# A change to a kernel

A Trainium2 kernel in raw Bass. Each change is traced through the code before it is run; then its result is given, and at the end why.

## The inputs

From the reference program:

~~~python
kernel_name = 'mk_sandwich_d1_jaxref_r8_84cd4a'
~~~

The reference program's inputs, by name, type and shape:

~~~text
L0_attn_x: float32 [8, 512, 128]
L0_attn_norm_g: float32 [128]
L0_attn_norm_b: float32 [128]
L0_attn_Wq: float32 [128, 1024]
L0_attn_Wkv: float32 [128, 2048]
L0_attn_q_scale: float32 [64]
L0_attn_k_scale: float32 [64]
L0_attn_null_kv: float32 [16, 4, 64]
L0_attn_Wout: float32 [1024, 128]
L0_ffn_weight: float32 [128, 128]
L0_ffn_bias: float32 [128]
~~~

## The kernel

This version passes the check below. Parts that the changes do not touch are left out, as marked.

~~~python
from contextlib import ExitStack
import concourse.bass as bass
from concourse import mybir
F32 = mybir.dt.float32
F32R = mybir.dt.float32r
ALU = mybir.AluOpType
ACT = mybir.ActivationFunctionType
AX = mybir.AxisListType
B, N, DIM = 8, 512, 128
H, DH, NNULL = 16, 64, 2
PAIRS = H // 2
TT = N // 128
# ... lines 13 to 22 left out
EPS = 1e-5
# ... lines 24 to 69 left out
class Body:
    def __init__(self, b, first=False, last=False):
        self.b, self.first, self.last = b, first, last
# ... lines 73 to 80 left out
    def _at(self, bank, key):
        if key in self.uses[bank]:
            return self.start[bank] + self.uses[bank].index(key)
        before = self.before[bank]
        return self.start[bank] - (len(before) - before.index((key[0], key[1] + self.shift)))
    def w(self, *key):
        bank = next(i for i, uses in enumerate(self.uses) if key in uses)
# ... lines 88 to 90 left out
    def late(self, u):
        return self.start[1] + sum(len(slot(LATE, s, self.first, self.last)) for s in range(u))
    def n(self, *key):
        return self._at(TURN, key)
    def place(self, table, u):
        return slot(table, u, self.first, self.last)
    def closing(self, u):
        return END_FIRST.get(u, []) if self.first else []
    def ahead(self, v):
        return v < PAIRS or not self.last
    def behind(self, v):
        return v >= 0 or not self.first
    def pair(self, v):
        return self.b * PAIRS + v
class Prologue(Body):
    def __init__(self):
        self.b, self.first, self.last = -1, False, False
# ... lines 108 to 110 left out
class Tail(Body):
    def __init__(self):
        last = Body(B - 1, last=True)
        self.b, self.first, self.last = B - 1, False, True
        self.uses, self.before, self.shift = USES_TAIL, last.uses, 0
        self.start = [s + len(u) for s, u in zip(last.start, last.uses)]
def every_batch(eng, prologue, body, tail):
    prologue(Prologue())
    body(Body(0, first=True))
    with eng.Fori(1, B - 1) as b:
        body(Body(b))
    body(Body(B - 1, last=True))
    tail(Tail())
def wait_apart(eng, sem, value, carrier):
# ... lines 125 to 132 stand in the diff
    maxima = nc.dram_tensor("maxima", (B * PAIRS, 2, N), F32, kind="Internal").ap()
    v_ends = nc.dram_tensor("v_ends", (B, NNULL, H * DH), F32, kind="Internal").ap()
    with ExitStack() as ctx:
        def sb(name, shape, dt=F32):
            return ctx.enter_context(nc.sbuf_tensor(name, shape, dt))
        def split(name, shape):
            return [sb(f"{name}_{part}", shape, F32R) for part in ("hi", "lo")]
        def psum(name, shape):
            return ctx.enter_context(nc.psum_tensor(name, shape, F32))
        def sem(name):
            return ctx.enter_context(nc.semaphore(name))
# ... lines 144 to 149 stand in the diff
        wf_sb, wdT = sb("wf_sb", [128, 128]), sb("wdT", [128, 128])
        bias_sb = sb("bias_sb", [128, DIM])
        g_sb, b_sb = sb("g_sb", [128, 1]), sb("b_sb", [128, 1])
        qs_sb, ks_sb, qk_scale = sb("qs_sb", [128, 1]), sb("ks_sb", [128, 1]), sb("qk_scale", [128, 1])
        null_k, null_sq = sb("null_k", [128, PAIRS, NNULL]), sb("null_sq", [128, PAIRS, NNULL])
        null_r = sb("null_r", [128, PAIRS, NNULL])
        null_v = sb("null_v", [128, H * DH])
        x_in = sb("x_in", [128, TT, DIM])
        x1 = sb("x1", [128, TT, DIM])
# ... lines 159 to 172 stand in the diff
        q_hi, q_lo = [[sb(f"q_{part}{s}", [128, N], F32R) for s in range(2)] for part in ("hi", "lo")]
        k_rows = sb("k_rows", [128, PAIRS * KEYS], F32R)
        q_rows = [sb(f"q_rows{s}", [128, N], F32R) for s in range(2)]
        v_sb = sb("v_sb", [128, KT, H * DH])
        r_s = sb("r_s", [128, N])
        sq = sb("sq", [128, 2, N])
        ss, ln_ss, r_tok = sb("ss", [128, 4 * TT]), sb("ln_ss", [128, 4 * TT]), sb("r_tok", [128, 4 * TT])
        qn, kn = [sb(name, [128, TT, 256]) for name in ("qn", "kn")]
        probs_sb = [sb(f"probs{s}", [128, 2, PW]) for s in range(2)]
        probs = [[t[:, h, :] for h in range(2)] for t in probs_sb]
        added = [[sb(f"added{s}{h}", [128, QN[1]]) for h in range(2)] for s in range(2)]
        heads = sb("heads", [128, PAIRS, N])
        w_in = heads[:, 0:6, :].rearrange("p (w a) n -> p w (a n)", w=3)
        y_sb, u_sb, tmp = (sb(n, [128, TT, DIM]) for n in ("y_sb", "u_sb", "tmp"))
        amax, scl, rscl = sb("amax", [128, TT * 4]), sb("scl", [128, TT * 4]), sb("rscl", [128, TT * 4])
        g_x, g_s, g_h, g_y = (sb(n, [128, N]) for n in ("g_x", "g_s", "g_h", "g_y"))
        scale_rows, large = sb("scale_rows", [1, 2 * DH]), sb("large", [1, 1])
        is_large = sb("is_large", [1, 1], mybir.dt.int32)
        def flat(t):
            return t[:].rearrange("p t d -> p (t d)")
        wd_sb, xd, xdT, xnT_f, out_sb = g_y[:, 0:128], g_y[:], flat(u_sb), flat(tmp), g_s
        ps_scores = psum("ps_scores", [128, 4, 512])
# ... lines 195 to 199 left out
        x_loaded, x1_loaded, out_stored = sem("x_loaded"), sem("x1_loaded"), sem("out_stored")
# ... lines 201 to 214 left out
        weighted, headed = sem("weighted"), sem("headed")
        y_summed = sem("y_summed")
        step = sem("step")
        var_ready, rstd_ready, var_ln = sem("var_ready"), sem("rstd_ready"), sem("var_ln")
        fvar_ready, frstd_ready, fvar_ln = sem("fvar_ready"), sem("frstd_ready"), sem("fvar_ln")
        normed = sem("normed")
# ... lines 221 to 230 stand in the diff
        pool_waited, dve_waited = sem("pool_waited"), sem("dve_waited")
        scales_in, found, large_found = sem("scales_in"), sem("found"), sem("large_found")
        s_dist_in, s_loaded, s_step = sem("s_dist_in"), sem("s_loaded"), sem("s_step")
        s_var, s_rstd, s_turn, s_turned = sem("s_var"), sem("s_rstd"), sem("s_turn"), sem("s_turned")
        s_features, s_projected = sem("s_features"), sem("s_projected")
# ... lines 236 to 238 left out
        s_x, s_xT, s_xnT = x1, flat(u_sb), flat(y_sb)
        s_wq, s_wk = g_x[:, 0:128], g_x[:, 128:256]
        s_q, s_k = probs[0][0][:, 0:N], probs[0][1][:, 0:N + NNULL]
        s_qr, s_kr = probs[1][0][:, 0:N], probs[1][1][:, 0:N + NNULL]
        s_dist, s_biased = v_sb[:, 0, 0:DIST], v_sb[:, 1, 0:N + NNULL]
        s_slopes, s_max, s_neg = amax[:, 0:2], scl[:, 0:2 * TT], rscl[:, 0:2 * TT]
        S_LOADS = 8
        S_ROUNDS = B * PAIRS
        S_STEPS = 31
        def each_pair(eng, one):
            with eng.Fori(0, B) as b:
# ... lines 250 to 258 left out
        HALF = [slice(0, DH), slice(DH, 128)]
        BIAS = [slice(0, PAD + 1), slice(DH, DH + PAD + 1)]
        block = ctx.enter_context(nc.Block())
        @block.sync
        def _(sp):
# ... lines 264 to 267 left out
            for i, t in enumerate((q_scale, k_scale)):
                sp.dma_start(scale_rows[:, DH * i:DH * i + DH], t.rearrange("(a n) -> a n", a=1)).then_inc(scales_in, 16)
            sp.dma_start(x_in[:], one(x_t, 0)).then_inc(x_loaded, 16)
# ... lines 271 to 279 left out
            for b in range(B):
                sp.dma_start(x_ends[NNULL * b:NNULL * b + NNULL, :], x[b, N - NNULL:N, :]).then_inc(ends_in, 16)
            sp.dma_start(w_in[:, 2, :], wkv[:, 1024:2048]).then_inc(weights_in[2], 16)
            sp.dma_start(wf_sb[:], weight).then_inc(late_in, 16)
            sp.dma_start(bias_sb[:], bias.partition_broadcast(128)).then_inc(late_in, 16)
# ... lines 285 to 288 left out
            def search():
                nulls = null_kv.rearrange("h c (d a) -> h c d a", a=1)
                sp.dma_start(s_dist, c_dist).then_inc(s_dist_in, 16)
                def one_pair(b, u, i):
# ... lines 293 to 295 left out
                    for half in range(2):
                        for n in range(NNULL):
                            src = nulls[bass.ds(u * 2 + half, 1), 2 * n].rearrange("h d a -> (h d) a")
# ... lines 299 to 302 left out
                    for half in range(2):
                        sp.dma_start(maxima[bass.ds(i, 1), half].rearrange("a (t p) -> p (a t)", p=128),
                                     s_neg[:, TT * half:TT * half + TT], allow_slow_non_contiguous=True).then_inc(s_stored, 16)
# ... lines 306 to 308 left out
            def store(b):
                sp.dma_start(one(out_t, b), out_sb[:].rearrange("p (t d) -> p t d", d=DIM)).then_inc(out_stored, 16)
            def store_ends(c, k):
                n, bank = c.w("e", k)
                sp.wait_ge(work_evacuated[bank], n + 1)
                cols = slice(512 * k, 512 * k + 512)
                sp.dma_start(v_ends.rearrange("b n d -> (b n) d")[:, cols], v_sb[0:ENDS, KT - 1, cols]) \
                    .then_inc(v_ends_out[k], 16)
            def load_ends(c, b, k):
                sp.wait_ge(weighted, c.pair(0) + 4 if k == 0 else c.pair(0))
                sp.wait_ge(v_ends_out[k], 16)
                cols = slice(512 * k, 512 * k + 512)
                sp.dma_start(v_sb[0:NNULL, KT - 1, cols], v_ends[bass.ds(b, 1), :, cols].rearrange("b n d -> (b n) d")) \
                    .then_inc(v_ends_in[k], 16)
            def load_x1(b):
                sp.dma_start(x1[:], one(x_t, b)).then_inc(x1_loaded, 16)
            def prologue(c):
                load_x1(0)
            def body(c):
                if not c.first:
                    load_ends(c, c.b, 1)
                if not c.last:
                    sp.wait_ge(normed, c.b * 2 + 1)
                    sp.dma_start(x_in[:], one(x_t, c.b + 1)).then_inc(x_loaded, 16)
# ... lines 333 to 340 left out
            def tail(c):
                for k in range(2):
                    sp.wait_ge(out_ready, B + k)
                    sp.dma_start(out_t[B - 1, :, 2 * k:2 * k + 2, :],
                                 out_sb[:, 256 * k:256 * k + 256].rearrange("p (t d) -> p t d", d=DIM)).then_inc(out_stored, 16)
                sp.wait_ge(out_stored, 16 * (B + 1))
# ... lines 347 to 352 stand in the diff
                    pool.dma_start(null_k[HALF[half], :, n], null4[0, half, n], allow_slow_non_contiguous=True) \
                        .then_inc(null_in, 16)
            pool.memset(null_v[:], 0.0).then_inc(cleared, 1)
            for t in [t[:] for t in xlnT]:
                pool.memset(t[:, 0:NNULL].bitcast(F32), 0.0)
# ... lines 358 to 360 left out
            for s, loaded in enumerate((rows_in, rows_late)):
                pairs = slice(0, 2) if s == 0 else slice(2, PAIRS)
# ... lines 363 to 366 left out
            def mask(c, u, j):
                for half in range(2):
# ... lines 369 to 373 left out
                    for kt in CHUNKS[j]:
                        if kt > 0:
                            width = min(128, QN[kt])
                            tk = p[:, PCOL[kt]:PCOL[kt] + width]
                            last = pool.affine_select(out=tk, in_=tk, compare_op=ALU.is_ge, fill=0.0,
                                                      base=0, pattern=[[1, width]], channel_multiplier=-1)
                    if j == 1:
                        last.then_inc(masked_early, 1)
                    if j == NC - 1:
                        last.then_inc(masked, 1)
            def add_first(c, u):
                if c.behind(u - 2):
                    pool.wait_ge(work_filled[TURN], c.n("sum", u - 2) + 1)
                for half in range(2):
                    p, a = probs[u % 2][half], added[u % 2][half]
                    pool.wait_ge(masked_early, c.pair(u) * 2 + half + 1)
                    pool.tensor_tensor(a[:], p[:, Q0[1]:N], p[:, PCOL[1]:PCOL[1] + QN[1]], ALU.add).then_inc(adding, 1)
            def add_rest(c, u):
                for half in range(2):
                    p, a = probs[u % 2][half], added[u % 2][half]
                    pool.wait_ge(masked, c.pair(u) * 2 + half + 1)
                    for kt in range(2, KT):
                        at = Q0[kt] - Q0[1]
                        pool.wait_ge(adding, c.pair(u) * 6 + half * 2 + kt)
# ... lines 398 to 404 left out
            def set_rows(c, v):
                if not isinstance(c, Prologue):
                    wait_apart(pool, scored, (c.pair(v) - 1) * 2 * NC, pool_waited)
                with pool.If(large_flag > 0):
                    for half in range(2):
                        row = DH * half + MAX_ROW
                        pool.dma_start(q_rows[v % 2][row:row + 1, :], maxima[bass.ds(c.pair(v), 1), half]).then_inc(max_in, 16)
                    wait_apart(pool, max_in, c.pair(v) * 32 + 32, pool_waited)
# ... lines 413 to 430 left out
        def _(act):
            act.preload_act_table_set("natural_log_exp_and_others")
            def search():
                def one_pair(b, u, i):
                    for k in range(2):
                        act.wait_ge(s_var, i * 2 + k + 1)
                        act.activation(lnv[:], var[:], ACT.Ln).then_inc(s_ln, 1)
                        act.wait_ge(s_ln, i * 3 + k + 1)
                        act.activation(rstd[:], lnv[:], ACT.Exp, scale=-0.5).then_inc(s_rstd, 1)
# ... lines 440 to 442 left out
                    act.activation(s_kr[:, 0:NNULL], ps_work[:, 0, 0:NNULL], ACT.Ln).then_inc(s_ln, 1)
                    act.wait_ge(s_ln, i * 3 + 3)
                    act.activation(s_qr, s_qr, ACT.Exp, scale=-0.5)
                    act.activation(s_kr, s_kr, ACT.Exp, scale=-0.5).then_inc(s_roots, 1)
                each_pair(act, one_pair)
            if_large(act, search)
            def exps(c, u, j):
# ... lines 450 to 454 left out
                act.activation(probs_sb[v % 2][:, :, p0:p0 + CW[j]], ps_scores[:, k % 4:k % 4 + 2, 0:CW[j]], ACT.Exp) \
                    .then_inc(exped, 2)
            def squares(c, u):
                if isinstance(c, Prologue) and u > 5:
                    act.wait_ge(early_filled, u - 5)
                    act.wait_ge(reduced, u - 5)
                    src = ps_scores[:, 2 * (u - 6):2 * (u - 6) + 2, :]
                else:
                    act.wait_ge(work_filled[0], c.tok(u) + 1)
                    src = ps_work[:, 0:2, :]
                act.activation(sq[:], src, ACT.Square).then_inc(squared, 1)
            def roots(c, u):
                act.wait_ge(reduced, c.pair(u) + 4)
                act.activation(ln_ss[:], ss[:], ACT.Ln).then_inc(ss_ln, 1)
                act.wait_ge(ss_ln, c.pair(u) + 4)
                act.activation(r_tok[:], ln_ss[:], ACT.Exp, scale=-0.5).then_inc(rooted, 1)
            def root_sum(c, v):
                n = c.n("sum", v)
                act.wait_ge(work_filled[TURN], n + 1)
                act.activation(r_s[:], ps_work[:, TURN, :], ACT.Ln).then_inc(work_evacuated[TURN], 1)
                act.wait_ge(work_evacuated[TURN], n + 1)
                act.activation(r_s[:], r_s[:], ACT.Exp, scale=-1.0).then_inc(root_ready, 1)
            def high_q(c, v):
                n, bank = c.w("qT", v)
                act.wait_ge(work_filled[bank], n + 1)
                if not isinstance(c, Prologue):
                    act.wait_ge(scored, (c.pair(v) - 1) * 2 * NC)
                act.activation(q_hi[v % 2][:], ps_work[:, bank, :], ACT.Copy, scale=qk_scale[:, 0:1]).then_inc(q_high, 1)
            def high_k(c, v):
                n, bank = c.w("kT", v)
# ... lines 485 to 492 stand in the diff
                n, bank = c.w("xT", k)
                act.wait_ge(work_filled[bank], n + 1)
                if k == 0:
                    act.activation(xlnT[0][:, NNULL:NNULL + N], ps_work[:, bank, :], ACT.Copy).then_inc(x_high[0], 1)
                else:
                    act.activation(xnT_f, ps_work[:, bank, :], ACT.Identity, bias=b_sb[:, 0:1], scale=g_sb[:, 0:1]) \
                        .then_inc(work_evacuated[bank], 1)
                    act.wait_ge(work_evacuated[bank], n + 1)
                    act.activation(xnT[0][:], xnT_f, ACT.Copy).then_inc(x_high[1], 1)
            def evacuate_work(c, uses):
                for what, t in uses:
                    if what == "xT":
                        high_x(c, t)
                    if on_scalar(what, t):
                        n, bank = c.w(what, t)
                        cols = slice(512, 1024) if what == "v1" else slice(0, 512)
                        act.wait_ge(work_filled[bank], n + 1)
                        if what == "e":
                            act.wait_ge(v_ends_cleared, 1)
                            act.activation(v_sb[0:ENDS, KT - 1, 512 * t:512 * t + 512], ps_work[0:ENDS, bank, :], ACT.Copy) \
                                .then_inc(work_evacuated[bank], 1)
                            continue
                        act.activation(v_sb[:, t, cols], ps_work[:, bank, :], ACT.Copy).then_inc(work_evacuated[bank], 1)
            def split_weights(k, parts):
# ... lines 517 to 531 stand in the diff
                high_k(c, PAIRS)
                act.wait_ge(null_ready, 2)
                act.activation(null_r[:], null_sq[:], ACT.Ln).then_inc(null_ln, 1)
                act.wait_ge(null_ln, 1)
                act.activation(null_r[:], null_r[:], ACT.Exp, scale=-0.5).then_inc(null_r_ready, 1)
                roots(c, 6)
# ... lines 538 to 544 left out
                act.activation(endsT[0][:], ps_heads[:, AT_ENDS], ACT.Copy).then_inc(ends_high, 1)
                act.wait_ge(late_in, 16 * N_LATE)
            def body(c):
                for u in STEPS:
# ... lines 549 to 552 left out
                    if c.ahead(group_of(u)[1]):
                        squares(c, u)
                    exps(c, u, 0)
                    if c.ahead(u + 2):
                        high_k(c, u + 2)
# ... lines 558 to 564 stand in the diff
                    if c.behind(u - 1):
                        root_sum(c, u - 1)
                    evacuate_work(c, c.place(MIDDLE, u))
# ... lines 568 to 583 stand in the diff
            def search():
                def one_pair(b, u, i):
                    pe.wait_ge(s_turn, i + 1)
                    for k, src in enumerate((xln, xn)):
                        for t in range(TT):
                            mm = pe.transpose(ps_work[:, k, 128 * t:128 * t + 128], src[:, t, :], ident[:])
# ... lines 590 to 595 left out
                    pe.matmul(ps_heads[:], ones2[:], s_kr[:, NNULL:NNULL + N], start=True, stop=True)
                    pe.matmul(ps_work[:, 0, 0:NNULL], ones2[:], s_kr[:, 0:NNULL], start=True, stop=True).then_inc(s_summed, 1)
                    pe.wait_ge(s_operands, i + 1)
                    for half in range(2):
                        for t in range(TT):
                            n = half * TT + t
                            if n > 1:
                                pe.wait_ge(s_read, i * 2 * TT + n - 1)
                            q = s_q[HALF[half], 128 * t:128 * t + 128]
                            at = 2 * (n % 2)
                            pe.matmul(ps_scores[:, at, :], q, s_k[HALF[half], 0:N], start=True, stop=True)
                            pe.matmul(ps_scores[:, at + 1, 0:NNULL], q, s_k[HALF[half], N:N + NNULL],
# ... lines 608 to 623 left out
            def project(c, u):
                what, v = group_of(u)
                weights, src, lead = (w_q, xnT, 0) if what == "q" else (w_k, xlnT, NNULL)
                cols = slice(128 * (v % PAIRS), 128 * (v % PAIRS) + 256)
# ... lines 628 to 633 left out
                dst = ps_scores[:, 2 * (u - 6):2 * (u - 6) + 2, :] if early else ps_work[:, 0:2, :]
# ... lines 635 to 639 left out
            def turn(c, what, v):
                src, col = (qn if what == "qT" else kn), 128 * (v % 2)
# ... lines 642 to 647 left out
            def scores(c, u, j):
# ... lines 649 to 651 left out
                if j == 0:
# ... lines 653 to 655 left out
                    pe.wait_ge(rows_set, c.pair(u) + 1)
# ... lines 657 to 659 left out
                for kt in CHUNKS[j]:
                    at_keys = u * KEYS + 128 * kt
                    end = min(128 * kt + 128, KEYS)
                    tiles = [k_hi[:, u, 128 * kt:end], k_lo[:, u, 128 * kt:end],
# ... lines 664 to 673 left out
            def weigh(c, u):
# ... lines 675 to 680 left out
                if c.behind(u - 1):
                    pe.wait_ge(headed, k)
# ... lines 683 to 689 left out
            def sums(c, u):
                o = use_work(c, "sum", u)
                pe.wait_ge(summed, c.pair(u) * 2 + 2)
                for half in range(2):
                    pe.matmul(o[HALF[half], 0:Q0[1]], ones, probs[u % 2][half][:, 0:Q0[1]], start=True, stop=True)
                for half in range(2):
                    mm = pe.matmul(o[HALF[half], Q0[1]:], ones, added[u % 2][half][:], start=True, stop=True)
                mm.then_inc(work_filled[TURN], 1)
# ... lines 698 to 711 left out
            def turn_x(c, b, k):
                src = (xln, xn)[k]
# ... lines 714 to 723 left out
            def project_out(c, k):
                pe.wait_ge(headed, c.pair(0))
# ... lines 726 to 740 left out
            def prologue(c):
# ... lines 742 to 750 left out
                pe.transpose(ps_heads[:, AT_ENDS], x_ends[:], ident[0:ENDS, 0:ENDS]).then_inc(ends_turned, 1)
# ... lines 752 to 758 left out
            def fill(c, uses):
                for what, t in uses:
# ... lines 761 to 766 left out
                    if what == "yl":
                        o = use_work(c, "yl", t)
                        pe.wait_ge(headed, c.pair(PAIRS - 2))
# ... lines 770 to 780 left out
            def body(c):
                for u in STEPS:
# ... lines 783 to 794 left out
                    if c.last and u == PAIRS - 1:
# ... lines 796 to 798 left out
                    if c.behind(u - 1):
                        sums(c, u - 1)
# ... lines 801 to 806 left out
                        pe.wait_ge(work_evacuated[0], c.tok(u) + 1)
                    fill(c, c.place(LATE, u))
                    fill(c, c.closing(u))
                    if not (c.last and u == PAIRS - 1):
                        scores(c, u, 2)
# ... lines 812 to 819 stand in the diff
                        for i in range(2):
                            mm = add_out(ps_work[:, k, 128 * i:128 * i + 128], 2 * k + i, [v], True)
                        if v == PAIRS - 1:
                            mm.then_inc(y_summed, 1)
                pe.wait_ge(exped, B * PAIRS * 2 * NC)
                f = (ps_heads, ps_scores[:, 3, :])
# ... lines 826 to 829 left out
                pe.wait_ge(step, DVE_STEPS_PRO + DVE_STEPS_FIRST + (B - 2) * DVE_STEPS_LOOP + DVE_STEPS_SCALED)
                for i in range(12):
                    pe.matmul(ps_scores[:, 2, 0:128], ident[:], bias_sb[:], start=True, stop=True)
                for k in range(2):
                    pe.wait_ge(xd_ready, B + k)
                    for i in range(2):
                        at = 256 * k + 128 * i
                        mm = pe.transpose(ps_scores[:, k, 128 * i:128 * i + 128], xd[:, at:at + 128], ident[:])
                    mm.then_inc(xd_turned, 1)
                for k in range(2):
                    pe.wait_ge(xd_copied, k + 1)
                    for i in range(2):
                        at = 256 * k + 128 * i
                        mm = pe.matmul(f[k][:, 128 * i:128 * i + 128], xdT[:, at:at + 128], wdT[:], start=False, stop=(i == 1))
                    mm.then_inc(f_summed, 1)
            every_batch(pe, prologue, body, tail)
        @block.vector
        def _(dve):
            own = Steps(dve, step, dve_waited)
            stepped, settle = own.stepped, own.settle
# ... lines 850 to 854 left out
            dve.tensor_tensor(scale_rows[:, 0:DH], scale_rows[:, 0:DH], scale_rows[:, DH:2 * DH], ALU.mult).then_inc(found, 1)
# ... lines 856 to 859 left out
            def search():
# ... lines 861 to 864 left out
                def one_pair(b, u, i):
                    sown.start(i * S_STEPS)
                    dve.wait_ge(s_loaded, i * (16 * S_LOADS) + 16 * S_LOADS)
                    for k, (src, dst) in enumerate(((s_x, xln), (xln, xn))):
# ... lines 869 to 872 left out
                        dve.tensor_scalar(var[:], mv[:, :, 1], EPS, None, ALU.add).then_inc(s_var, 1)
                        dve.wait_ge(s_rstd, i * 2 + k + 1)
                        for t in range(TT):
                            ins_ = dve.tensor_scalar(dst[:, t, :], src[:, t, :], mv[:, t, 0:1], rstd[:, t:t + 1],
                                                     ALU.subtract, ALU.mult)
# ... lines 878 to 883 left out
                    dve.tensor_scalar(s_xnT, ps_work[:, 1, :], g_sb[:, 0:1], b_sb[:, 0:1], ALU.mult, ALU.add) \
# ... lines 885 to 887 left out
                    sdo(dve.tensor_copy(s_k[:, NNULL:NNULL + N], ps_work[:, 1, :]))
                    sdo(dve.tensor_tensor(s_qr, s_q, s_q, ALU.mult))
                    dve.tensor_tensor(s_kr, s_k, s_k, ALU.mult).then_inc(s_squares, 1)
                    dve.wait_ge(s_roots, i + 1)
                    sdo(dve.scalar_tensor_tensor(s_q, s_qr, 1e12, s_q, ALU.min, ALU.mult))
                    sdo(dve.tensor_scalar(s_q, s_q, qk_scale[:, 0:1], None, ALU.mult))
                    dve.scalar_tensor_tensor(s_k, s_kr, 1e12, s_k, ALU.min, ALU.mult).then_inc(s_operands, 1)
                    dve.wait_ge(s_dist_in, 16)
                    for half in range(2):
                        for t in range(TT):
                            n = half * TT + t
                            dve.wait_ge(s_scored, i * 2 * TT + n + 1)
                            at = 2 * (n % 2)
                            raw = ps_scores[:, at:at + 2, :].rearrange("p a n -> p (a n)")[:, 0:N + NNULL]
                            dist = s_dist[:, 384 - 128 * t:384 - 128 * t + N + NNULL]
                            dve.scalar_tensor_tensor(s_biased, dist, s_slopes[:, half:half + 1], raw,
                                                     ALU.mult, ALU.add).then_inc(s_read, 1)
                            dve.wait_ge(s_read, i * 2 * TT + n + 1)
                            sdo(dve.tensor_reduce(s_max[:, n:n + 1], s_biased, AX.X, ALU.max))
                    dve.tensor_scalar(s_neg, s_max, -1.0, None, ALU.mult).then_inc(s_maxima, 1)
# ... lines 908 to 910 left out
                dve.tensor_tensor(qk_scale[:], qs_sb[:], ks_sb[:], ALU.mult).then_inc(found, 1)
                dve.wait_ge(found, 3)
                dve.tensor_scalar(qk_scale[:], qk_scale[:], SCALE, None, ALU.mult).then_inc(found, 1)
                dve.wait_ge(found, 4)
                each_pair(dve, one_pair)
# ... lines 916 to 931 stand in the diff
                                             ALU.subtract, ALU.mult)
# ... lines 933 to 951 stand in the diff
                    .then_inc(ends_normed, 1)
            def ends_split():
                dve.wait_ge(ends_high, 1)
                dve.tensor_tensor(endsT[1][:], ps_heads[:, AT_ENDS], endsT[0][:], ALU.subtract).then_inc(ends_low, 1)
            def prep_xn(b):
                dve.wait_ge(rstd_ready, b * 2 + 2)
                standardise(xn, xln, mv, rstd).then_inc(normed, 1)
            def evacuate_x(c, k):
                mid = slice(NNULL, NNULL + N)
                if k == 0:
                    src = fetch(c, "xT", 0)
                    dve.wait_ge(x_high[0], c.b + 2)
                    dve.tensor_tensor(xlnT[1][:, mid], src, xlnT[0][:, mid], ALU.subtract).then_inc(evacuated(c, "xT", k), 1)
                else:
                    dve.wait_ge(x_high[1], c.b + 2)
                    dve.tensor_tensor(xnT[1][:], xnT_f, xnT[0][:], ALU.subtract).then_inc(xn_split, 1)
            def evacuate_v(c, what, t):
                half = int(what[1])
                cols = slice(512 * half, 512 * half + 512)
                src = fetch(c, what, t)
                if t == 0:
                    ins_ = dve.tensor_tensor(v_sb[:, 0, cols], src, null_v[:, cols], ALU.add)
                else:
                    ins_ = dve.tensor_copy(v_sb[:, t, cols], src)
                ins_.then_inc(evacuated(c, what, t), 1)
            def reduce_squares(c, u):
                dve.wait_ge(squared, c.pair(u) + 4)
                dve.tensor_reduce(ss[:], sq[:].rearrange("p w (g d) -> p (w g) d", d=DH), AX.X, ALU.add).then_inc(reduced, 1)
            def normalise(c, u):
                what, v = group_of(u)
                early = isinstance(c, Prologue) and u > 5
                dve.wait_ge(rooted, c.pair(u) + 4)
                if early:
                    dve.wait_ge(early_filled, u - 5)
                    src = ps_scores[:, 2 * (u - 6):2 * (u - 6) + 2, :]
                else:
                    fetch(c, "tok", u)
                    src = ps_work[:, 0:2, :]
# ... lines 990 to 992 left out
                dst = qn if what == "q" else kn
# ... lines 994 to 997 left out
            def split_k(c, v):
                u = v % PAIRS
                mid = slice(NNULL, NNULL + N)
                src = fetch(c, "kT", v)
                dve.wait_ge(k_high, c.pair(v) + 1)
                dve.tensor_tensor(k_lo[:, u, mid], src, k_hi[:, u, mid], ALU.subtract).then_inc(evacuated(c, "kT", v), 1)
            def split_q(c, v):
                s = v % 2
                src = fetch(c, "qT", v)
                dve.wait_ge(q_high, c.pair(v) + 1)
                dve.scalar_tensor_tensor(q_lo[s][:], src, qk_scale[:, 0:1], q_hi[s][:],
                                         ALU.mult, ALU.subtract).then_inc(evacuated(c, "qT", v), 1)
            def finish_heads(c, u):
                dve.wait_ge(root_ready, c.pair(u) + 1)
                dve.wait_ge(weighted, c.pair(u) + 1)
                dve.tensor_tensor(heads[:, u % PAIRS, :], ps_heads[:, :], r_s[:], ALU.mult).then_inc(headed, 1)
            def quantise_scale(src, width):
                nb = width // 32
                stepped(dve.tensor_reduce(amax[:, 0:nb], blocks(src), AX.X, ALU.max, apply_absolute_value=True))
                settle()
                stepped(dve.tensor_scalar(scl[:, 0:nb], amax[:, 0:nb], 1 / 7.5, 1e-30, ALU.mult, ALU.max))
                settle()
                stepped(dve.reciprocal(rscl[:, 0:nb], scl[:, 0:nb]))
                settle()
                stepped(dve.tensor_tensor(blocks(g_x[:, 0:width]), blocks(src), spread(rscl[:, 0:nb], nb), ALU.mult))
                settle()
            def quantise_step(width):
                exponent, gh = g_h[:, 0:width].bitcast(mybir.dt.int32), g_h[:, 0:width]
                stepped(dve.tensor_scalar(exponent, g_x[:, 0:width].bitcast(mybir.dt.int32), 0x7F800000, None,
                                          ALU.bitwise_and))
                settle()
                stepped(dve.tensor_scalar(gh, gh, 1.0, 1 / 16, ALU.max, ALU.mult))
                settle()
            def quantise_round(width):
                gx, gs, gh, gy = (g[:, 0:width] for g in (g_x, g_s, g_h, g_y))
                stepped(dve.scalar_tensor_tensor(gs, gh, 1.5 * 2 ** 24, gx, ALU.mult, ALU.add))
                settle()
                stepped(dve.scalar_tensor_tensor(gy, gh, -1.5 * 2 ** 24, gs, ALU.mult, ALU.add))
                settle()
                stepped(dve.tensor_tensor(gs, gy, gx, ALU.subtract))
                settle()
            def quantise_ties(width):
                gx, gs, gh, gy = (g[:, 0:width] for g in (g_x, g_s, g_h, g_y))
                stepped(dve.tensor_tensor(gs, gs, gh, ALU.is_equal))
                settle()
                stepped(dve.tensor_tensor(gs, gs, gh, ALU.mult))
                settle()
            def quantise_end(width, done):
                nb = width // 32
                gs, gy = g_s[:, 0:width], g_y[:, 0:width]
                stepped(dve.scalar_tensor_tensor(gy, gs, -2.0, gy, ALU.mult, ALU.add))
                settle()
                dve.tensor_tensor(blocks(gy), blocks(gy), spread(scl[:, 0:nb], nb), ALU.mult).then_inc(done, 1)
# ... lines 1051 to 1053 left out
                return a.rearrange("p (a e) -> p a e", e=1).to_broadcast([128, nb, 32])
            def finish_y(c, k):
                src = fetch(c, "y", k)
                dve.tensor_copy(flat(y_sb)[:, 256 * k:256 * k + 256], src[:, 0:256]).then_inc(evacuated(c, "y", k), 1)
                if k == 1:
# ... lines 1059 to 1065 stand in the diff
            def finish_x1(b):
                dve.wait_ge(x1_loaded, b * 16 + 16)
# ... lines 1068 to 1074 stand in the diff
                settle()
                if not (isinstance(b, int) and b == 0):
                    dve.wait_ge(out_stored, 16 * b)
                quantise_scale(flat(u_sb), N)
            def finish_f(c):
                n, bank = c.w("f", 0)
                dve.tensor_tensor(y_sb[:], fetch(c, "f", 0).rearrange("p (t d) -> p t d", d=DIM),
# ... lines 1082 to 1088 stand in the diff
                settle()
                dve.tensor_tensor(out_sb[:], flat(tmp), flat(x1), ALU.add).then_inc(out_ready, 1)
            def evacuate(c, uses):
                for what, t in uses:
                    if what in ("u0", "v0", "v1") and not on_scalar(what, t):
# ... lines 1094 to 1096 left out
                    if what == "xd":
                        dve.tensor_copy(xdT, fetch(c, "xd", 0)).then_inc(evacuated(c, "xd", 0), 1)
# ... lines 1099 to 1104 left out
            def low_weights(k, parts):
                dve.wait_ge(w_high, k + 1)
                dve.tensor_tensor(parts[1][:], w_in[:, k, :], parts[0][:], ALU.subtract).then_inc(w_low, 1)
            def prologue(c):
# ... lines 1109 to 1120 left out
                dve.tensor_tensor(null_sq[:], null_k[:], null_k[:], ALU.mult).then_inc(null_ready, 1)
                dve.wait_ge(consts_in, 16 * N_CONST)
                stepped(dve.tensor_tensor(qk_scale[:], qs_sb[:], ks_sb[:], ALU.mult))
                settle()
                dve.tensor_scalar(qk_scale[:], qk_scale[:], SCALE, None, ALU.mult).then_inc(qk_scaled, 1)
# ... lines 1126 to 1147 left out
            def body(c):
                own.start(DVE_STEPS_PRO if c.first else (c.b - 1) * DVE_STEPS_LOOP + (DVE_STEPS_PRO + DVE_STEPS_FIRST))
                for u in STEPS:
# ... lines 1151 to 1160 left out
                    if not c.last:
# ... lines 1162 to 1165 left out
                    if not c.first:
                        if u == 2:
                            scale_y(c.b - 1)
                        if u == 3:
                            start_xd(c.b - 1)
                    elif u == 3:
                        quantise_scale(wf_sb[:], 128)
                    width = 128 if c.first else N
# ... lines 1174 to 1185 left out
                    if not c.last and u == 1:
                        prep_xn(c.b + 1)
                if not c.first:
                    finish_out(c.b - 1)
                if c.first:
# ... lines 1191 to 1206 stand in the diff
                quantise_ties(N)
                stepped(dve.scalar_tensor_tensor(g_y[:], g_s[:], -2.0, g_y[:], ALU.mult, ALU.add))
                settle()
                for k in range(2):
                    half = g_y[:, 256 * k:256 * k + 256]
# ... lines 1212 to 1226 stand in the diff
class Steps:
    def __init__(self, eng, sem, carrier):
        self.carrier = carrier
        self.eng, self.sem, self.base, self.k = eng, sem, 0, 0
    def start(self, base):
        self.base, self.k = base, 0
    def stepped(self, ins):
        self.k += 1
        ins.then_inc(self.sem, 1)
    def settle(self, apart=False):
        if apart:
            wait_apart(self.eng, self.sem, self.base + self.k, self.carrier)
        else:
            self.eng.wait_ge(self.sem, self.base + self.k)
# ... lines 1241 to 1244 left out
def _constants():
# ... lines 1246 to 1252 left out
    keys = np.arange(N + NNULL)
    query = np.arange(N)[None, :] + NNULL
    krows = np.zeros((2, PAD + 1, PAIRS, N + NNULL), np.float32)
    qrows = np.zeros((PAD + 1, N), np.float32)
    krows[:, MAX_ROW, :, :] = 1.0
    for kt in range(KT):
        for n, part in enumerate(parts):
# ... lines 1260 to 1298 left out
~~~

## The check

Each version is built for the chip and then run in the instruction-level simulator with its race detector on. The run must end, and the outputs must be finite and agree with the reference within bounds. A version can fail by a data race, a semaphore race, a deadlock, NaN or inf, wrong values, a read of memory that it has not written, or a refusal by the build. The simulator fills memory that was never written with NaN and refuses most reads of bytes that still belong to an earlier tile. The race detector takes semaphore waits and drains, with what follows from them, as order. Queue order serves between TensorE's matmuls and transposes, except in the row-tile case below; on another engine it does not order a compute instruction's write after an earlier compute instruction's read, whatever the distance. It also counts as data races, when nothing orders them, two engines on one PSUM bank and 32-partition quadrant, reads included; two matmuls from different row tiles of one tiling mode into one bank and quadrant; and two Pool instructions in which different Q7 cores both read or both write the same 16 partitions, the cores being counted from each operand's start partition. A wait on an engine's compute instruction covers its earlier compute instructions. Most reads of SBUF or PSUM bytes last written under another tensor's name are refused, padding included.

## Change 1, to the kernel above

~~~diff
--- before.py
+++ after.py
@@ -125,8 +125,8 @@
     eng.wait_ge(sem, value)
     if not isinstance(value, int):
         eng.sem_inc(carrier, 1)
-DVE_STEPS_PRO, DVE_STEPS_FIRST, DVE_STEPS_LOOP = 20, 28, 56
-DVE_STEPS_SCALED = 63
+DVE_STEPS_PRO, DVE_STEPS_FIRST, DVE_STEPS_LOOP = 12, 20, 36
+DVE_STEPS_SCALED = 45
 def layer(nc, ins, out):
     (x, norm_g, norm_b, wq, wkv, q_scale, k_scale, null_kv, wout, weight, bias,
      c_ident, c_ones2, c_krows, c_qrows, c_dist, c_slopes) = ins
@@ -144,6 +144,7 @@
         ident = sb("ident", [128, 128])
         ones2 = sb("ones2", [128, 128])
         ones_sb = sb("ones", [128, 128])
+        eps_sb = sb("eps", [128, 1])
         ones = ones_sb[:, 0:DH]
         w_q, w_k, w_v = (split(n, [128, H * DH]) for n in ("w_q", "w_k", "w_v"))
         wout_sb = sb("wout_sb", [128, PAIRS, DIM])
@@ -159,14 +160,14 @@
         stats, mv = sb("stats", [128, TT, 6]), sb("mv", [128, TT, 2])
         var, lnv, rstd = sb("var", [128, TT]), sb("lnv", [128, TT]), sb("rstd", [128, TT])
         fstats, fmv = sb("fstats", [128, TT, 6]), sb("fmv", [128, TT, 2])
-        fvar, flnv, frstd = sb("fvar", [128, TT]), sb("flnv", [128, TT]), sb("frstd", [128, TT])
+        flnv, frstd = sb("flnv", [128, TT]), sb("frstd", [128, TT])
         xln, xn = sb("xln", [128, TT, DIM]), sb("xn", [128, TT, DIM])
         xlnT = split("xlnT", [128, KEYS])
         ENDS = B * NNULL
         AT_ENDS = slice(128, 128 + ENDS)
         x_ends = sb("x_ends", [ENDS, DIM])
         end_stats, end_mv = sb("end_stats", [ENDS, 6]), sb("end_mv", [ENDS, 2])
-        end_var, end_ln, end_rstd = (sb(n, [ENDS, 1]) for n in ("end_var", "end_ln", "end_rstd"))
+        end_ln, end_rstd = (sb(n, [ENDS, 1]) for n in ("end_ln", "end_rstd"))
         endsT = split("endsT", [128, ENDS])
         xnT = split("xnT", [128, N])
         k_hi, k_lo = split("k", [128, PAIRS, KEYS])
@@ -221,10 +222,11 @@
         xd_ready, out_ready = sem("xd_ready"), sem("out_ready")
         null_in, null_ln, null_r_ready = sem("null_in"), sem("null_ln"), sem("null_r_ready")
         xd_turned, xd_copied, f_summed = sem("xd_turned"), sem("xd_copied"), sem("f_summed")
+        eps_set, tiles_centred, tiles_scaled = sem("eps_set"), sem("tiles_centred"), sem("tiles_scaled")
         wd_ready, null_ready = sem("wd_ready"), sem("null_ready")
         qk_scaled = sem("qk_scaled")
         ends_in, ends_var, ends_logged, ends_rooted = sem("ends_in"), sem("ends_var"), sem("ends_logged"), sem("ends_rooted")
-        ends_stats, ends_mean = sem("ends_stats"), sem("ends_mean")
+        ends_stats = sem("ends_stats")
         ends_normed, ends_turned, ends_high, ends_low = sem("ends_normed"), sem("ends_turned"), sem("ends_high"), sem("ends_low")
         v_ends_cleared, v_ends_out = sem("v_ends_cleared"), [sem(f"v_ends_out{k}") for k in range(2)]
         v_ends_in = [sem(f"v_ends_in{k}") for k in range(2)]
@@ -347,6 +349,7 @@
             every_batch(sp, prologue, body, tail)
         @block.gpsimd
         def _(pool):
+            pool.memset(eps_sb[:], EPS).then_inc(eps_set, 1)
             null4 = null_kv.rearrange("(u a) (n c) d -> c a n d u", a=2, c=2)
             for half in range(2):
                 for n in range(NNULL):
@@ -485,8 +488,8 @@
                 act.wait_ge(work_filled[bank], n + 1)
                 act.activation(k_hi[:, v % PAIRS, NNULL:NNULL + N], ps_work[:, bank, :], ACT.Copy).then_inc(k_high, 1)
             def rstd_of(ready, k, v, ln, ln_done, dst, done):
-                act.wait_ge(ready, k + 1)
-                act.activation(ln[:], v[:], ACT.Ln).then_inc(ln_done, 1)
+                act.wait_ge(ready, (k + 1) * TT)
+                act.activation(ln[:], v[:, :, 1], ACT.Ln, bias=eps_sb[:, 0:1]).then_inc(ln_done, 1)
                 act.wait_ge(ln_done, k + 1)
                 act.activation(dst[:], ln[:], ACT.Exp, scale=-0.5).then_inc(done, 1)
             def high_x(c, k):
@@ -517,15 +520,19 @@
                 act.wait_ge(weights_in[k], 16)
                 act.activation(parts[0][:], w_in[:, k, :], ACT.Copy).then_inc(w_high, 1)
             def prologue(c):
-                rstd_of(var_ready, 0, var, lnv, var_ln, rstd, rstd_ready)
-                rstd_of(var_ready, 1, var, lnv, var_ln, rstd, rstd_ready)
+                act.wait_ge(eps_set, 1)
+                rstd_of(var_ready, 0, mv, lnv, var_ln, rstd, rstd_ready)
+                rstd_of(var_ready, 1, mv, lnv, var_ln, rstd, rstd_ready)
                 split_weights(0, w_k)
                 act.wait_ge(cleared, 2)
                 high_x(c, 0)
                 act.wait_ge(consts_in, 16 * N_CONST)
                 high_x(c, 1)
                 split_weights(1, w_q)
-                rstd_of(ends_var, 0, end_var, end_ln, ends_logged, end_rstd, ends_rooted)
+                act.wait_ge(ends_var, 1)
+                act.activation(end_ln[:], end_mv[:, 1:2], ACT.Ln, bias=eps_sb[0:ENDS, 0:1]).then_inc(ends_logged, 1)
+                act.wait_ge(ends_logged, 1)
+                act.activation(end_rstd[:], end_ln[:], ACT.Exp, scale=-0.5).then_inc(ends_rooted, 1)
                 squares(c, 5)
                 roots(c, 5)
                 squares(c, 6)
@@ -558,7 +565,7 @@
                     if c.ahead(group_of(u)[1]):
                         roots(c, u)
                     if u in (2, 3, 7) and not c.first:
-                        rstd_of(fvar_ready, (c.b - 1) * 3 + (2, 3, 7).index(u), fvar, flnv, fvar_ln, frstd, frstd_ready)
+                        rstd_of(fvar_ready, (c.b - 1) * 3 + (2, 3, 7).index(u), fmv, flnv, fvar_ln, frstd, frstd_ready)
                     exps(c, u, 1)
                     if c.last and u == PAIRS - 1:
                         exps(c, u, 2)
@@ -568,16 +575,22 @@
                     evacuate_work(c, c.place(LATE, u))
                     evacuate_work(c, c.closing(u))
                     if u in (0, 1) and not c.last:
-                        rstd_of(var_ready, (c.b + 1) * 2 + u, var, lnv, var_ln, rstd, rstd_ready)
+                        rstd_of(var_ready, (c.b + 1) * 2 + u, mv, lnv, var_ln, rstd, rstd_ready)
+            def scale_half(k, dst):
+                act.wait_ge(tiles_centred, 2 * k + 2)
+                act.wait_ge(frstd_ready, (B - 1) * 3 + k + 1)
+                for t in (2, 3):
+                    act.activation(dst[:, t, :], dst[:, t, :], ACT.Copy, scale=frstd[:, t:t + 1]).then_inc(tiles_scaled, 1)
             def tail(c):
                 root_sum(c, PAIRS - 1)
-                for k in range(2):
-                    rstd_of(fvar_ready, (B - 1) * 3 + k, fvar, flnv, fvar_ln, frstd, frstd_ready)
+                for k, dst in enumerate((tmp, u_sb)):
+                    rstd_of(fvar_ready, (B - 1) * 3 + k, fmv, flnv, fvar_ln, frstd, frstd_ready)
+                    scale_half(k, dst)
                 for k in range(2):
                     act.wait_ge(xd_turned, k + 1)
-                    act.activation(xdT[:, 256 * k:256 * k + 256], ps_scores[:, k, 0:256], ACT.Copy) \
-                        .then_inc(xd_copied, 1)
-                rstd_of(fvar_ready, (B - 1) * 3 + 2, fvar, flnv, fvar_ln, frstd, frstd_ready)
+                    act.activation(xdT[:, 256 * k:256 * k + 256], ps_scores[:, k, 0:256], ACT.Copy).then_inc(xd_copied, 1)
+                rstd_of(fvar_ready, (B - 1) * 3 + 2, fmv, flnv, fvar_ln, frstd, frstd_ready)
+                scale_half(2, tmp)
             every_batch(act, prologue, body, tail)
         @block.tensor
         def _(pe):
@@ -812,8 +825,9 @@
                 if c.first:
                     pe.wait_ge(wout_in, 16)
             def tail(c):
+                pe.wait_ge(headed, c.pair(PAIRS - 1))
+                sums(c, PAIRS - 1)
                 weigh(c, PAIRS - 1)
-                sums(c, PAIRS - 1)
                 for v in (PAIRS - 2, PAIRS - 1):
                     pe.wait_ge(headed, c.pair(v) + 1)
                     for k in range(2):
@@ -916,16 +930,14 @@
             if_large(dve, search)
             def evacuated(c, *key):
                 return work_evacuated[c.w(*key)[1]]
-            def layer_stats(src, st, agg, v, ready, filled_tiles=None):
+            def layer_stats(src, st, agg, ready, filled_tiles=None):
                 for t in range(TT):
                     if filled_tiles is not None:
                         dve.wait_ge(filled_tiles, t // 2 + 1)
                     stepped(dve.bn_stats(st[:, t, :], src(t)))
                 settle(apart=True)
                 for t in range(TT):
-                    stepped(dve.bn_aggr(agg[:, t, :], st[:, t, :]))
-                settle()
-                dve.tensor_scalar(v[:], agg[:, :, 1], EPS, None, ALU.add).then_inc(ready, 1)
+                    dve.bn_aggr(agg[:, t, :], st[:, t, :]).then_inc(ready, 1)
             def standardise(dst, src, agg, r, by_tile=False):
                 for t in range(TT):
                     last = dve.tensor_scalar(dst[:, t, :], src(t) if by_tile else src[:, t, :], agg[:, t, 0:1], r[:, t:t + 1],
@@ -933,19 +945,17 @@
                 return last
             def prep_stats(b):
                 dve.wait_ge(x_loaded, b * 16 + 16)
-                layer_stats(lambda t: x_in[:, t, :], stats, mv, var, var_ready)
+                layer_stats(lambda t: x_in[:, t, :], stats, mv, var_ready)
             def prep_xln(b):
                 dve.wait_ge(rstd_ready, b * 2 + 1)
                 standardise(xln, x_in, mv, rstd).then_inc(normed, 1)
                 dve.wait_ge(normed, b * 2 + 1)
-                layer_stats(lambda t: xln[:, t, :], stats, mv, var, var_ready)
+                layer_stats(lambda t: xln[:, t, :], stats, mv, var_ready)
             def ends_statistics():
                 dve.wait_ge(ends_in, 16 * B)
                 dve.bn_stats(end_stats[:], x_ends[:]).then_inc(ends_stats, 1)
                 dve.wait_ge(ends_stats, 1)
-                dve.bn_aggr(end_mv[:], end_stats[:]).then_inc(ends_mean, 1)
-                dve.wait_ge(ends_mean, 1)
-                dve.tensor_scalar(end_var[:], end_mv[:, 1:2], EPS, None, ALU.add).then_inc(ends_var, 1)
+                dve.bn_aggr(end_mv[:], end_stats[:]).then_inc(ends_var, 1)
             def ends_scale():
                 dve.wait_ge(ends_rooted, 1)
                 dve.tensor_scalar(x_ends[:], x_ends[:], end_mv[:, 0:1], end_rstd[:, 0:1], ALU.subtract, ALU.mult) \
@@ -1059,7 +1069,7 @@
                     for i in range(2):
                         n, bank = c.w("y", i)
                         dve.wait_ge(work_evacuated[bank], n + 1)
-                    layer_stats(lambda t: y_sb[:, t, :], fstats, fmv, fvar, fvar_ready)
+                    layer_stats(lambda t: y_sb[:, t, :], fstats, fmv, fvar_ready)
             def scale_y(b, y=lambda t: y_sb[:, t, :]):
                 dve.wait_ge(frstd_ready, b * 3 + 1)
                 stepped(standardise(tmp, y, fmv, frstd, True))
@@ -1068,7 +1078,7 @@
                 settle()
                 stepped(dve.tensor_tensor(x1[:], tmp[:], x1[:], ALU.add))
                 settle()
-                layer_stats(lambda t: x1[:, t, :], fstats, fmv, fvar, fvar_ready)
+                layer_stats(lambda t: x1[:, t, :], fstats, fmv, fvar_ready)
             def start_xd(b):
                 dve.wait_ge(frstd_ready, b * 3 + 2)
                 stepped(standardise(u_sb, x1, fmv, frstd))
@@ -1082,7 +1092,7 @@
                                   bias_sb[:].rearrange("p (a d) -> p a d", a=1).to_broadcast([128, TT, DIM]),
                                   ALU.add).then_inc(work_evacuated[bank], 1)
                 dve.wait_ge(work_evacuated[bank], n + 1)
-                layer_stats(lambda t: y_sb[:, t, :], fstats, fmv, fvar, fvar_ready)
+                layer_stats(lambda t: y_sb[:, t, :], fstats, fmv, fvar_ready)
             def finish_out(b):
                 dve.wait_ge(frstd_ready, b * 3 + 3)
                 stepped(standardise(tmp, y_sb, fmv, frstd))
@@ -1191,16 +1201,30 @@
                     own.check(DVE_STEPS_FIRST)
                 elif not c.last:
                     own.check(DVE_STEPS_LOOP)
+            def scale_halves(k, dst, src):
+                for t in (2, 3):
+                    dve.tensor_scalar(dst[:, t, :], src(t), fmv[:, t, 0:1], None, ALU.subtract).then_inc(tiles_centred, 1)
+                dve.wait_ge(frstd_ready, (B - 1) * 3 + k + 1)
+                for t in (0, 1):
+                    stepped(dve.tensor_scalar(dst[:, t, :], src(t), fmv[:, t, 0:1], frstd[:, t:t + 1],
+                                              ALU.subtract, ALU.mult))
             def tail(c):
                 finish_heads(c, PAIRS - 2)
                 finish_heads(c, PAIRS - 1)
                 def tiles_of(banks):
                     return lambda t: banks[t // 2][:, 128 * (t % 2):128 * (t % 2) + 128]
                 y = tiles_of((ps_work[:, 0, :], ps_work[:, 1, :]))
-                layer_stats(y, fstats, fmv, fvar, fvar_ready, y_summed)
-                scale_y(B - 1, y)
+                layer_stats(y, fstats, fmv, fvar_ready, y_summed)
+                dve.wait_ge(fvar_ready, ((B - 1) * 3 + 1) * TT)
+                scale_halves(0, tmp, y)
+                dve.wait_ge(tiles_scaled, 2)
                 finish_x1(B - 1)
-                start_xd(B - 1)
+                dve.wait_ge(fvar_ready, ((B - 1) * 3 + 2) * TT)
+                scale_halves(1, u_sb, lambda t: x1[:, t, :])
+                dve.wait_ge(tiles_scaled, 4)
+                settle()
+                dve.wait_ge(out_stored, 16 * (B - 1))
+                quantise_scale(flat(u_sb), N)
                 assert own.k == DVE_STEPS_SCALED, own.k
                 quantise_step(N)
                 quantise_round(N)
@@ -1212,15 +1236,14 @@
                     dve.tensor_tensor(blocks(half), blocks(half), spread(scl[:, 8 * k:8 * k + 8], 8), ALU.mult) \
                         .then_inc(xd_ready, 1)
                 f = tiles_of((ps_heads, ps_scores[:, 3, :]))
-                layer_stats(f, fstats, fmv, fvar, fvar_ready, f_summed)
-                dve.wait_ge(frstd_ready, (B - 1) * 3 + 3)
+                layer_stats(f, fstats, fmv, fvar_ready, f_summed)
+                dve.wait_ge(fvar_ready, ((B - 1) * 3 + 3) * TT)
+                scale_halves(2, tmp, f)
+                settle()
                 for k in range(2):
-                    tiles, cols = slice(2 * k, 2 * k + 2), slice(256 * k, 256 * k + 256)
-                    for t in (2 * k, 2 * k + 1):
-                        last = dve.tensor_scalar(tmp[:, t, :], f(t), fmv[:, t, 0:1], frstd[:, t:t + 1],
-                                                 ALU.subtract, ALU.mult)
-                    stepped(last)
-                    settle()
+                    cols = slice(256 * k, 256 * k + 256)
+                    if k == 1:
+                        dve.wait_ge(tiles_scaled, 6)
                     dve.tensor_tensor(out_sb[:, cols], flat(tmp)[:, cols], flat(x1)[:, cols], ALU.add).then_inc(out_ready, 1)
             every_batch(dve, prologue, body, tail)
     return nc
~~~

### Trace

1. The hunks, in order.
- Step constants: PRO 20→12, FIRST 28→20, LOOP 56→36, SCALED 63→45.
- SBUF: `eps_sb` [128,1] added; `fvar` and `end_var` dropped. `var` stays.
- Semaphores: `eps_set`, `tiles_centred`, `tiles_scaled` added; `ends_mean` dropped.
- Pool: memset of `eps_sb`.
- ACT: `rstd_of` reads `v[:, :, 1]` with an eps bias and waits `(k + 1) * TT`; the ends have their own Ln/Exp; calls take `mv`/`fmv`; `scale_half` added in the tail.
- PE tail: `wait_ge(headed, ...)`, then `sums` before `weigh`.
- DVE: `layer_stats` lets each `bn_aggr` increment `ready`, with no last settle or tensor_scalar; ends likewise; `scale_halves` in the tail; `start_xd(B-1)` written out; final output loop rearranged.

2. Step constants. Each `layer_stats` had 4 + 4 stepped instructions and now has 4. The prologue has two (x, xln): 20−8=12. The first body has two: 28−8=20. A middle body has five (two preparatory, then y, x1, f): 56−20=36. The last body has three, and the tail has two before the assert: 63−20=43. `scale_halves` steps twice where `scale_y` and `start_xd` stepped once: 43+2=45. All four agree, so the assert and PE's wait on `step` (12+20+6·36+45) match.

3. `eps_sb`. Pool writes it and increments `eps_set`; ACT runs `act.wait_ge(eps_set, 1)` at the head of its prologue, before any `rstd_of`. The large-scale search on ACT reads `var`, not eps. The ends use partitions 0:16 of it, already written. A [128,1] bias pointer is a normal operand of ACTIVATE per the Trainium skill's ScalarE page. Shapes: `mv[:, :, 1]` is [128,4], as is `lnv`.

4. `ready` counts. `var_ready` gains 4 per call: first ACT wait (0+1)·4=4, second 8; body b with u=0 waits ((b+1)·2+1)·4, for b=3 that is 36, which is 9 calls. `fvar_ready` has three calls for each of batches 0..6, so 84 before the tail; the tail waits 88, 92, 96 on ACT and on DVE. One engine does all the increments, in order. No other producer can meet those waits.

5. Can `bn_aggr` overwrite `mv` or `fmv` while ACT still reads it, now that ACT reads them directly? The next `layer_stats` follows a DVE wait on `rstd_ready` or `frstd_ready`, which the Exp increments after the Ln completed (`ln_done`). DVE's own `standardise` reads are followed by `bn_stats` and `settle(apart=True)`, which covers earlier DVE instructions before the aggregates write. The same two facts protect both buffers.

6. What did the removed settle cover? It ordered `bn_aggr` reading `st` before the next `bn_stats` write. Now rstd readiness comes only after ACT saw all four aggregates, and DVE waits on it first. DVE reads of `agg` as scalars in `standardise` use the same chain. In the tail, centring happens before that wait, but `dve.wait_ge(fvar_ready, ((B - 1) * 3 + 1) * TT)` stands before `scale_halves`, and likewise for k=1 and 2. The ends: `ends_scale` waits `ends_rooted`, which follows `ends_var`.

7. Tail, k=0. DVE centres tiles 2 and 3 from `ps_work` bank 1 into `tmp`, `tiles_centred`=2. ACT waits 2 and `frstd_ready` 22, scales in place, `tiles_scaled`=2. DVE scales tiles 0 and 1, disjoint from ACT's columns, and waits `tiles_scaled` 2; `finish_x1` settles before it reads `tmp`. ACT touches only SBUF here, so there is no PSUM conflict with DVE's reads. Older reads of `tmp` by `finish_out(B-2)` precede the settled `bn_stats`.

8. Tail, k=1. `x1` is summed, settled, then its statistics are taken. Centring writes `u_sb`; its older readers (PE's projection for batch B-2) were finished before the f statistics of B-2. ACT waits `tiles_centred` 4; DVE waits `tiles_scaled` 4, settles tiles 0 and 1, waits `out_stored` 112, then quantises. That is the same store wait 16·b with b=7 as `start_xd` had.

9. Does ACT's rewrite of `frstd` race its own reads in `scale_half`, given that ACT queue order does not order a write after a read? The k=0 reads finish with `tiles_scaled` 2, DVE waits on it, then produces `fvar_ready` 92, which ACT awaits before the Ln and Exp. From k=1 to k=2 the chain is `tiles_scaled` 4, then `fvar_ready` 96. `flnv` is protected because `scale_half` waits `frstd_ready` after the Exp. DVE's reads of `frstd` are also covered by those aggregates.

10. Later write of `xdT` over `u_sb` by ACT: it waits `xd_turned`, which follows `xd_ready`, which follows all DVE quantising and `tiles_scaled` 4. Ordered.

11. Tail, k=2. `f` tiles 2 and 3 lie in `ps_scores` bank 3, complete at `f_summed` 2. The first output half reads tiles 0 and 1 of `tmp` after `settle()`; the second waits `tiles_scaled` 6. `out_sb` aliases `g_s`; the last DVE users are covered by the settle in `layer_stats`. `out_ready` still gets 7+2 increments.

12. PE reorder. `sums(63)` lets ACT's `root_sum` overwrite `r_s`, which DVE's `finish_heads(62)` reads. Formerly `weigh`'s wait on `headed` came first. Now `pe.wait_ge(headed, c.pair(PAIRS - 1))` waits 63, exactly the completion of pair 62. Those heads need `root_ready` 63 and `weighted` 63, both from work before the tail, so no cycle. `sums` reads `probs` and `added` behind `summed` 128 from Pool, whose masking follows ACT's exponentials; the mask's own waits are left out, but the untouched body uses the same `summed` gate. `weigh(63)` afterwards gives `weighted` 64 for the last `finish_heads`.

13. Hang check of the tail: ACT waits centred 2, DVE centres before waiting for `frstd_ready`, and ACT computes frstd before waiting on centring. No cycle at k=0, 1 or 2. `f_summed` needs `xd_copied`, issued by ACT before its third `rstd_of`.

14. Operands and values: Copy with a pointer scale matches `high_q`; Ln(var+eps) equals the old sum then Ln. (x−mean)·rstd is unchanged apart from rounding. SBUF shrinks slightly; two net semaphores are added.

15. Weighing: no fault follows from the printed lines. The riskiest new access is the early `root_sum` write of `r_s`, closed by the added `headed` wait; next is ACT rewriting `frstd`, closed through `tiles_scaled` and `fvar_ready`. The forecast is that the version passes, the leftover doubt being in unprinted lines.

Verdict before the run: it passes the check (chance of passing: 88 in 100).

### Result

The version passed the check. It also gave the right result on a Trainium2 chip.

## Why change 1 passed

A near version failed with a data race:

~~~text
RaceCondition: Single-core race (core 0)
WRITE(r_s) without proper synchronization with prior op READ(r_s) which is DVE instruction #959, but this WRITE is only synchronized with DVE instructions through #953.
Prior Instruction I-6710 : DVE TensorTensor wait:S[weighted]>=63 out=[dt.float32@heads_set+3072:[[4096, 128], [1, 512]]] in=[dt.float32@ps_heads_set:[[512, 128], [1, 512]], dt.float32@r_s_set:[[512, 128], [1, 512]]] op=AluOpType.mult  update:S[headed]++1
[cut]
~~~

From that version to this one:

~~~diff
--- before.py
+++ after.py
@@ -826,4 +826,5 @@
                     pe.wait_ge(wout_in, 16)
             def tail(c):
+                pe.wait_ge(headed, c.pair(PAIRS - 1))
                 sums(c, PAIRS - 1)
                 weigh(c, PAIRS - 1)
~~~

The riskiest move is in the PE tail, where `sums(c, PAIRS - 1)` now comes before `weigh(c, PAIRS - 1)`. The sums increment `work_filled[TURN]`, and ACT's `root_sum` needs only that before it writes `r_s` with Ln. DVE's `finish_heads(c, PAIRS - 2)` still reads `r_s` to scale pair 62. The line that keeps order is `pe.wait_ge(headed, c.pair(PAIRS - 1))`. Its value is 7·8+7 = 63, reached only when the multiply of pair 62 has completed. The chain is that multiply, `headed`, PE, `work_filled[TURN]`, ACT's write.

The near version differs only by lacking this wait. Its message names a WRITE of `r_s` against a READ by a DVE TensorTensor that waits `weighted>=63`, multiplies `ps_heads` by `r_s` and increments `headed`: `finish_heads` for pair 62. The write was ordered only through DVE instruction #953, the read being #959. The message does not name the writer; likely it is the Ln in the tail's `root_sum`.

The deciding rule comes from the check's text and the message: semaphore waits, with what follows from them, must order a write on one engine after a read on another. The skill's overview agrees that engines synchronise only through semaphores.

The new wait closes no cycle: `root_sum` for pair 62 belongs to the last body. That `weighted` reaches 63 there rests on left-out lines, but the run ended.

The trace in hindsight. The forecast was right. Step 12 decided it: it named the early overwrite of `r_s` and closed it with the `headed` wait at 63, and the near version's race confirms that hazard. The recounts hold: step constants 12, 20, 36 and 45; `fvar_ready` 84 before the tail, then 88, 92 and 96; `summed` 128; `out_stored` 112; two net semaphores. Step 12 rested on left-out lines for what `weigh` waits on, for where `weighted` reaches 63, and for the masking waits. The pass settles, for the checker, the doubts about ACT reading `mv` and `fmv` directly, ACT scaling tiles in place, and a possible cycle in the tail; the chip run gave the right result.

To carry over. When a producer's work is moved ahead of a step that held a wait, follow its semaphore to the consumer on the other engine and check that the buffer this consumer overwrites has been released by its previous reader.
